# A change to a kernel

A Trainium2 kernel in raw Bass. Each change is traced through the code before it is run; then its result is given, and at the end why.

## The inputs

The reference program's inputs, by name, type and shape:

~~~text
L0_attn_x: float32 [4, 2048, 256]
L0_attn_Wqkv: float32 [768, 256]
L0_attn_bqkv: float32 [768]
L0_attn_Wpre: float32 [16, 16]
L0_attn_Wpost: float32 [16, 16]
L0_attn_Wout: float32 [256, 256]
L0_attn_bout: float32 [256]
L0_ffn_ln_gamma: float32 [256]
L0_ffn_ln_beta: float32 [256]
L0_ffn_mu: float32 [256, 16, 16]
L0_ffn_scale: float32 [1]
L0_ffn_w1: float32 [16, 256, 64]
L0_ffn_b1: float32 [16, 64]
L0_ffn_w2: float32 [16, 64, 256]
L0_ffn_b2: float32 [16, 256]
~~~

## The kernel

This version passes the check below. Parts that the changes do not touch are left out, as marked.

~~~python
from contextlib import ExitStack
import concourse.bass as bass
from concourse import mybir
import numpy as np
F32 = mybir.dt.float32
F32R = mybir.dt.float32r
F16 = mybir.dt.float16
I32 = mybir.dt.int32
ALU = mybir.AluOpType
ACT = mybir.ActivationFunctionType
X = mybir.AxisListType.X
P = 128
B, N, DIM = 4, 2048, 256
H, HD = 16, 16
HALF = HD // 2
KT = DIM // P
QI = P // H
TI = 16
NIT = N // (TI * QI)
TG = 8
GI = TG * QI
JT = N // P
# ... lines 23 to 43 stand in the diff
    with ctx:
        def sb(name, shape, dt=F32):
            return ctx.enter_context(nc.sbuf_tensor(name, shape, dt))
        def sem(name):
            return ctx.enter_context(nc.semaphore(name))
        d_x1 = nc.dram_tensor("d_x1", (B, NIT, P, DIM), F32).ap()
        d_xn = nc.dram_tensor("d_xn", (B, NIT, P, DIM), F32).ap()
# ... lines 51 to 60 stand in the diff
        at = sb("at", [P, KT, P])
        pr = sb("pr", [P, 2, N])
        ph = sb("ph", [P, 2, N], F16)
        pl = sb("pl", [P, 2, N], F16)
        rh = sb("rh", [P, P], F16)
        rl = sb("rl", [P, P], F16)
        rt = sb("rt", [P, P])
        wpre_s = sb("wpre_s", [P, H])
# ... lines 69 to 73 left out
        wout_s = sb("wout_s", [P, GQ, DIM])
# ... lines 75 to 86 left out
        rs = sb("rs", [P, 1])
        ot = sb("ot", [P, GQ, P])
# ... lines 89 to 98 left out
        colmax = sb("colmax", [P, ES])
# ... lines 100 to 112 left out
        def part(n):
            nonlocal o
            v = big[:, o:o + n]
            o += n
            return v
        cos_s, sin_s = pr[:, 0, :], pr[:, 1, :]
        phf = ph[:, :, :].rearrange("p a n -> p (a n)").bitcast(F32)
        plf = pl[:, :, :].rearrange("p a n -> p (a n)").bitcast(F32)
        wqk_s = plf[:, 0:KT * 4 * P].rearrange("p (k f) -> p k f", k=KT)
        wv_s = plf[:, KT * 4 * P:KT * (4 * P + DIM)].rearrange("p (k f) -> p k f", k=KT)
# ... lines 123 to 128 stand in the diff
        CT = part(JT * ES).rearrange("p (r e) -> p r e", r=JT)
        MB = part(ES)
        si = part(KT * DIM).rearrange("p (k d) -> p k d", k=KT)
        siT = part(KT * ES).rearrange("p (k e) -> p k e", k=KT)
        dg = part(KT * P).rearrange("p (k e) -> p k e", k=KT)
        SO = part(KT * DIM).rearrange("p (k d) -> p k d", k=KT)
        HB = part(EP * S).rearrange("p (a s) -> p a s", a=EP)
        HDg = part(EP * 2 * S).rearrange("p (a s) -> p a s", a=EP)
        Qf = Q[:, :, :].rearrange("p k n -> p (k n)")
        w1_s = Qf[:, 0:KT * E * HID].rearrange("p (k e h) -> p k e h", k=KT, e=E)
# ... lines 139 to 145 stand in the diff
        psM = ctx.enter_context(nc.psum_tensor("psM", [P, CW], F32))
        s_const = sem("s_const")
        s_setup = sem("s_setup")
        s_carry = sem("s_carry")
        s_gone = sem("s_gone")
        s_w = sem("s_w")
        s_xT = [sem("s_xT0"), sem("s_xT1")]
        s_qk = sem("s_qk")
# ... lines 154 to 159 stand in the diff
        s_A = sem("s_A")
        s_S = sem("s_S")
        s_mx = sem("s_mx")
        s_exp = sem("s_exp")
# ... lines 164 to 172 stand in the diff
        s_xb = sem("s_xb")
        s_y = sem("s_y")
        s_dv = sem("s_dv")
        s_nw = sem("s_nw")
        s_t1 = sem("s_t1")
# ... lines 178 to 190 left out
        s_CTc = sem("s_CTc")
        s_st = sem("s_st")
        s_ld = sem("s_ld")
        s_ldc = sem("s_ldc")
        s_mp = sem("s_mp")
# ... lines 196 to 203 stand in the diff
                  (gamma_s[:, :], gamma), (beta_s[:, :], beta), (scale_s[:, :], scale),
                  (mu_s[:, :, :], mu), (ident[:, :], ident_d)]
        def apart(e):
            e.sem_inc(s_carry, 1)
        def barrier(e, k):
            e.drain().then_inc(s_gone, 1)
            e.wait_ge(s_gone, 5 * k)
            apart(e)
# ... lines 212 to 224 left out
        def _(sp):
# ... lines 226 to 234 left out
            with sp.Fori(0, B) as b:
                for c in range(NC):
                    if c >= 2:
                        sp.wait_ge(s_v, b * (NC * 2) + 2 * (c - 1))
                    sp.dma_start(xT_s[c % 2], xT[b][:, :, c * CW:(c + 1) * CW]).then_inc(s_xT[c % 2], 16)
                barrier(sp, b * MEET + 2)
                def row_load(r):
                    R = b * NIT + r
                    sp.wait_ge(s_xb, R + 1)
                    sp.dma_start(xr[:, :], x[b][r]).then_inc(s_xr, 16)
                def row_stores(r):
                    R = b * NIT + r
                    sp.wait_ge(s_x1, R + 1)
                    sp.dma_start(d_x1[b][r], x1[:, :]).then_inc(s_st, 16)
                    sp.wait_ge(s_xn, R + 1)
                    sp.dma_start(d_xn[b][r], xn[:, :]).then_inc(s_st, 16)
                    sp.wait_ge(s_Lc, R + 1)
                    sp.dma_start(d_lg[b][r], lg[:, :]).then_inc(s_st, 16)
                    sp.wait_ge(s_CTc, R + 1 + 1)
                    sp.dma_start(d_ct[b][r], cT[:, :, :]).then_inc(s_st, 16)
# ... lines 255 to 288 left out
        def _(g):
# ... lines 290 to 293 left out
            with g.Fori(0, B) as b:
                for c in range(NC):
# ... lines 296 to 305 left out
                    g.tensor_tensor(Q[:, 0, n], tc, td, ALU.subtract).then_inc(s_rq, 1)
                    g.wait_ge(s_rq, base + 3)
                    g.tensor_tensor(tc, q0, sin_s[:, n], ALU.mult).then_inc(s_rq, 1)
                    g.tensor_tensor(td, q1, cos_s[:, n], ALU.mult).then_inc(s_rq, 1)
                    g.wait_ge(s_rq, base + 5)
                    g.tensor_tensor(Q[:, 1, n], tc, td, ALU.add).then_inc(s_rq, 1)
                barrier(g, b * MEET + 2)
                def premix(it, t, fresh):
                    T = (b * NIT + it) * TI + t
                    if not fresh:
                        g.wait_ge(s_S, T * NC - (TG - 1) * NC)
                    g.wait_ge(s_A, T * 3 + 1)
                    k = t % TG
                    i0 = it * (TI * QI) + t * QI
                    v = at[:, :, :].rearrange("p k (g i) -> p k g i", g=H)
                    g.tensor_tensor(v, Q[:, :, bass.ds(i0, QI)].unsqueeze(2).broadcast_to([P, KT, H, QI]),
                                    wpre_q[:, :].unsqueeze(1).unsqueeze(3).broadcast_to([P, KT, H, QI]),
                                    ALU.mult).then_inc(s_A, 1)
                    g.wait_ge(s_A, T * 3 + 1 + 1)
                    apart(g)
                    g.tensor_copy(AH[:, k, :, :], at[:, :, :]).then_inc(s_A, 1)
                    g.wait_ge(s_A, T * 3 + 2 + 1)
                    g.tensor_tensor(AL[:, k, :, :], at[:, :, :], AH[:, k, :, :].bitcast(F32),
                                    ALU.subtract).then_inc(s_A, 1)
                def add_bias(r):
                    R = b * NIT + r
                    g.wait_ge(s_xr, R * 16 + 16)
                    g.wait_ge(s_t1, R + 1)
                    g.tensor_tensor(xb[:, :], xr[:, :], bout_s[:, :], ALU.add).then_inc(s_xb, 1)
                def newton(r, k):
# ... lines 336 to 340 left out
                    for m in range(NEWTON):
# ... lines 342 to 344 left out
                        for op in ops:
                            g.wait_ge(s_nw, R * NW + n + 1)
                            apart(g)
                            op().then_inc(s_nw, 1)
                            n += 1
                        g.wait_ge(s_nw, R * NW + n + 1)
                        g.tensor_tensor(y, y, z, ALU.mult).then_inc(s_nw, 1)
                        n += 1
                    g.wait_ge(s_nw, R * NW + n + 1)
                    apart(g)
                    if k < 2:
                        g.tensor_copy(z, y).then_inc(s_root, 1)
                    else:
                        g.tensor_tensor(z, y, scale_s[:, :], ALU.mult).then_inc(s_root, 1)
# ... lines 359 to 371 stand in the diff
                barrier(g, b * MEET + 4)
        @block.scalar
        def _(a):
            barrier(a, 1)
            with a.Fori(0, B) as b:
                for c in range(NC):
                    for f in range(4):
                        a.wait_ge(s_qk, b * (4 * NC) + 4 * c + f + 1)
                        if c >= 2:
                            a.wait_ge(s_rq, b * (6 * NC) + 6 * (c - 1))
                            a.wait_ge(s_rk, b * (8 * NC) + 8 * (c - 1))
                        a.activation(raw[c % 2][:, f, :], psS[:, f, :], ACT.Identity,
                                     bias=bqk_s[:, f:f + 1]).then_inc(s_raw, 1)
                    for k, kr in enumerate((kr0, kr1)):
                        a.wait_ge(s_rk, b * (8 * NC) + 8 * c + 3 + 3 * k)
                        a.activation(KH[:, k, c * CW:(c + 1) * CW], kr, ACT.Copy).then_inc(s_kh, 1)
                barrier(a, b * MEET + 2)
                def exps(T, t, c, early):
                    cs = slice(c * CW, (c + 1) * CW)
                    if c == 0:
# ... lines 392 to 408 stand in the diff
                        a.wait_ge(s_D, (T - 1) * NC + 1)
# ... lines 410 to 421 stand in the diff
                    a.activation(xuT[:, :, :], psM[:, 0:DIM].rearrange("p (k n) -> p k n", k=KT),
                                 ACT.Copy).then_inc(s_xuTc, 1)
                def weigh(r):
                    R = b * NIT + r
                    a.wait_ge(s_nrm, R + 1)
                    a.activation(ew[:, :], lg[:, :], ACT.Exp, bias=nrm[:, 0:1], scale=1.0,
                                 accum_out=es_[:, 0:1]).then_inc(s_E, 1)
                def store_c(r):
                    R = b * NIT + r
                    a.wait_ge(s_CT, R + 1)
                    a.activation(cT[:, :, :], psM[:, 0:ES].rearrange("p (k n) -> p k n", k=KT),
                                 ACT.Copy).then_inc(s_CTc, 1)
                WORK = {ACT_SLOT["turn_u"]: turn, ACT_SLOT["weigh"]: weigh, ACT_SLOT["turn_c"]: store_c}
# ... lines 435 to 452 stand in the diff
                    for t in range(TI):
                        slot(it, t, False)
# ... lines 455 to 465 stand in the diff
                for q in range(4):
                    a.wait_ge(s_md, b * MD + MD_SUB + q + 1)
                    v = LG[:, 4 * q:4 * q + 4, :]
                    a.activation(v, v, ACT.Exp).then_inc(s_ma, 1)
                a.wait_ge(s_md, b * MD + MD_HZ)
                for e2 in range(2):
                    rows = slice(e2 * HID, (e2 + 1) * HID)
                    a.activation(HDg[rows, :, e2 * S:(e2 + 1) * S], HB[rows, :, :], ACT.Gelu)\
                        .then_inc(s_ma, 1)
# ... lines 475 to 482 stand in the diff
                            wpost_s[:, :].unsqueeze(2).broadcast_to([P, H, QI]),
                            imask_s[:, :].unsqueeze(1).broadcast_to([P, H, QI]), ALU.mult).then_inc(s_setup, 1)
            v.wait_ge(s_setup, 4)
            v.tensor_copy(rh[:, :], rt[:, :]).then_inc(s_setup, 1)
            v.wait_ge(s_setup, 5)
            v.tensor_tensor(rl[:, :], rt[:, :], rh[:, :], ALU.subtract).then_inc(s_setup, 1)
            sq = big[:, 0:KT * ES].rearrange("p (k e) -> p k e", k=KT)
            mv_, my, mz, mi = (big[:, 1024 + 256 * k:1280 + 256 * k] for k in range(4))
            mi = mi.bitcast(I32)
            v.tensor_tensor(sq, mu_s[:, :, :], mu_s[:, :, :], ALU.mult).then_inc(s_setup, 1)
            v.wait_ge(s_setup, 8)
            v.tensor_scalar(mv_, psM[:, 0:ES], NORM_EPS2, None, ALU.max).then_inc(s_setup, 1)
            n = 9
            def link(ins):
                nonlocal n
                ins.then_inc(s_setup, 1)
                n += 1
                v.wait_ge(s_setup, n)
            v.wait_ge(s_setup, 9)
            link(v.tensor_scalar(mi, mv_.bitcast(I32), 1, None, ALU.logical_shift_right))
            link(v.tensor_scalar(my.bitcast(I32), mi, -1.0, MAGIC, ALU.mult, ALU.add))
            for _ in range(NEWTON):
                link(v.tensor_tensor(mz, my, my, ALU.mult))
                link(v.tensor_tensor(mz, mz, mv_, ALU.mult))
                link(v.tensor_scalar(mz, mz, -0.5, 1.5, ALU.mult, ALU.add))
                link(v.tensor_tensor(my, my, mz, ALU.mult))
            link(v.tensor_tensor(mu_s[:, :, :], mu_s[:, :, :], my.unsqueeze(1).broadcast_to([P, KT, ES]), ALU.mult))
            barrier(v, 1)
            with v.Fori(0, B) as b:
                v.memset(colmax[:, :], LOW).then_inc(s_dv, 1)
                for c in range(NC):
                    n_ = slice(c * CW, (c + 1) * CW)
# ... lines 515 to 524 stand in the diff
                    if c >= 1:
                        v.wait_ge(s_rk, base)
                    v.tensor_tensor(ta, k0, cos_s[:, n_], ALU.mult).then_inc(s_rk, 1)
                    v.tensor_tensor(tb, k1, sin_s[:, n_], ALU.mult).then_inc(s_rk, 1)
                    v.wait_ge(s_rk, base + 2)
                    v.tensor_tensor(kr0, ta, tb, ALU.subtract).then_inc(s_rk, 1)
                    v.wait_ge(s_rk, base + 3)
                    v.tensor_tensor(ta, k0, sin_s[:, n_], ALU.mult).then_inc(s_rk, 1)
                    v.tensor_tensor(tb, k1, cos_s[:, n_], ALU.mult).then_inc(s_rk, 1)
                    v.wait_ge(s_rk, base + 5)
                    v.tensor_tensor(kr1, ta, tb, ALU.add).then_inc(s_rk, 1)
                    for k, kr in enumerate((kr0, kr1)):
                        v.wait_ge(s_kh, b * (2 * NC) + 2 * c + k + 1)
                        v.wait_ge(s_rk, base + 6)
                        v.tensor_tensor(KL[:, k, n_], kr, KH[:, k, n_].bitcast(F32),
                                        ALU.subtract).then_inc(s_rk, 1)
                barrier(v, b * MEET + 2)
                def chunk_max(T, c):
                    v.wait_ge(s_S, T * NC + c + 1)
                    if c == 0:
                        v.wait_ge(s_mx, T * 5 + 1)
                    v.tensor_reduce(mx[:, c:c + 1], psS[:, c, :], X, ALU.max).then_inc(s_mx, 1)
                def tile_max(T):
# ... lines 548 to 579 stand in the diff
                def chain(R, ins):
                    ins.then_inc(s_dv, 1)
                    cnt[0] += 1
                    v.wait_ge(s_dv, R * DV + cnt[0] + b + 1)
                    apart(v)
                def seed(R, src, low, op):
                    chain(R, v.tensor_scalar(va[:, 0:1], src, low, None, op))
                    chain(R, v.tensor_scalar(ia[:, 0:1], va[:, 0:1].bitcast(I32), 1, None,
                                             ALU.logical_shift_right))
                    v.tensor_scalar(ya[:, 0:1].bitcast(I32), ia[:, 0:1], -1.0, MAGIC,
                                    ALU.mult, ALU.add).then_inc(s_seed, 1)
                def residual(r):
                    R = b * NIT + r
                    cnt[0] = 0
                    v.wait_ge(s_y, R + 1 + 1)
                    v.wait_ge(s_xb, R + 1 + 1)
                    v.tensor_tensor(t1[:, :], psM[:, 0:DIM], xb[:, :], ALU.add).then_inc(s_t1, 1)
                    v.wait_ge(s_t1, R + 1 + 1)
# ... lines 598 to 602 left out
                def norm1(r):
                    R = b * NIT + r
                    v.wait_ge(s_root, R * 3 + 1)
                    v.wait_ge(s_st, R * 64 + 1)
                    v.tensor_scalar(x1[:, :], t1[:, :], mv[:, 0:1], za[:, 0:1],
                                    ALU.subtract, ALU.mult).then_inc(s_x1, 1)
                    v.wait_ge(s_x1, R + 1)
                    chain(R, v.bn_stats(st[:, :], x1[:, :]))
                def norm2(r):
# ... lines 612 to 616 left out
                def shift(r):
                    R = b * NIT + r
                    v.tensor_tensor(xn[:, :], t1[:, :], beta_s[:, :], ALU.add).then_inc(s_xn, 1)
                def squares(r):
# ... lines 621 to 626 left out
                def unit(r):
                    R = b * NIT + r
                    v.wait_ge(s_root, R * 3 + 3)
                    v.tensor_scalar(xu[:, :], xn[:, :], za[:, 0:1], None, ALU.mult).then_inc(s_xu, 1)
                def keep(r):
# ... lines 632 to 635 left out
                    v.tensor_reduce(nrm[:, 0:1], lg[:, :], X, ALU.max, negate=True).then_inc(s_nrm, 1)
                def column(r):
                    R = b * NIT + r
                    chain(R, v.tensor_tensor(colmax[:, :], colmax[:, :], lg[:, :], ALU.max))
                def combine(r):
                    R = b * NIT + r
                    v.wait_ge(s_E, R + 1)
                    chain(R, v.reciprocal(er[:, 0:1], es_[:, 0:1]))
                    v.tensor_scalar(ew[:, :], ew[:, :], er[:, 0:1], None, ALU.mult).then_inc(s_C, 1)
                MID = {DVE_MID["residual"]: residual, DVE_MID["norm1"]: norm1, DVE_MID["norm2"]: norm2,
                       DVE_MID["squares"]: squares, DVE_MID["unit"]: unit, DVE_MID["keep"]: keep,
# ... lines 647 to 690 stand in the diff
                            steps[t](NIT - 1)
                assert cnt[0] == DV, cnt
                barrier(v, b * MEET + 3)
                m0 = b * MD
                v.wait_ge(s_mp, b * MP + MP_MAXT)
                v.tensor_reduce(cm, psM[:, 0:ES].rearrange("p (k n) -> p k n", k=KT), X, ALU.max).then_inc(s_md, 1)
                v.wait_ge(s_md, m0 + MD_CM)
                v.tensor_tensor(dg, ident[:, :].unsqueeze(1).broadcast_to([P, KT, P]),
                                cm.unsqueeze(2).broadcast_to([P, KT, P]), ALU.mult).then_inc(s_md, 1)
# ... lines 700 to 703 left out
                for q in range(4):
# ... lines 705 to 707 left out
                    v.tensor_tensor(w, w, MB.unsqueeze(1).broadcast_to([P, 4, ES]), ALU.subtract).then_inc(s_md, 1)
# ... lines 709 to 711 left out
                v.tensor_tensor(si, psS[:, 0:2, 0:DIM], rslot.unsqueeze(2).broadcast_to([P, KT, DIM]),
                                ALU.mult).then_inc(s_md, 1)
# ... lines 714 to 716 left out
                v.tensor_tensor(HB, psS[:, 3, 0:EP * S].rearrange("p (a s) -> p a s", a=EP),
                                b1_s.unsqueeze(2).broadcast_to([P, EP, S]), ALU.add).then_inc(s_md, 1)
                v.memset(HDg, 0.0).then_inc(s_md, 1)
                v.wait_ge(s_mp, b * MP + MP_SO)
                v.tensor_tensor(SO, psP[:, :, 0:DIM], b2_s, ALU.add).then_inc(s_md, 1)
                v.wait_ge(s_ldc, b * 64 + 64)
                for r in range(JT):
                    v.wait_ge(s_mp, b * MP + MP_SO + r + 1)
                    v.tensor_tensor(X1[:, r, :], psS[:, r % 4, 0:DIM], X1[:, r, :], ALU.add).then_inc(s_md, 1)
                    v.wait_ge(s_md, m0 + MD_ROW + 2 * r + 1)
                    v.bn_stats(sts[:, r, :], X1[:, r, :]).then_inc(s_md, 1)
# ... lines 728 to 730 left out
                for r in range(JT):
                    last = v.bn_aggr(mv2[:, r, :], sts[:, r, :])
                last.then_inc(s_md, 1)
# ... lines 734 to 736 left out
                def step(ins):
# ... lines 738 to 757 left out
        def _(pe):
            pe.wait_ge(s_setup, 7)
            for k in range(KT):
                mm = pe.matmul(psM[:, 0:ES], ones[:, :], big[:, k * ES:(k + 1) * ES], start=k == 0, stop=k == KT - 1)
            mm.then_inc(s_setup, 1)
            barrier(pe, 1)
            with pe.Fori(0, B) as b:
                pe.wait_ge(s_w, b * 64 + 64)
                for c in range(NC):
                    xc = xT_s[c % 2]
                    pe.wait_ge(s_xT[c % 2], b * (8 * NC) + 16 * (c // 2) + 16)
                    for f in range(4):
                        if c >= 1:
                            pe.wait_ge(s_raw, b * (4 * NC) + 4 * (c - 1) + f + 1)
                        for k in range(KT):
                            mm = pe.matmul(psS[:, f, :], wqk_s[:, k, f * P:(f + 1) * P], xc[:, k, :],
                                           start=k == 0, stop=k == KT - 1)
                        mm.then_inc(s_qk, 1)
                    for h in range(2):
                        if c >= 1:
                            pe.wait_ge(s_vc, b * (2 * NC) + 2 * (c - 1) + h + 1)
                        for j in range(2):
                            for k in range(KT):
                                j0 = (2 * h + j) * P
                                mm = pe.matmul(psP[:, h, j * DIM:(j + 1) * DIM], xc[:, k, j0:j0 + P],
                                               wv_s[:, k, :], start=k == 0, stop=k == KT - 1)
                        mm.then_inc(s_v, 1)
                barrier(pe, b * MEET + 2)
                def scores(T, t, c, fresh):
                    k8 = t % TG
                    if c == 0:
                        pe.wait_ge(s_A, T * 3 + 3 + 1)
                    if not fresh:
                        pe.wait_ge(s_exp, (T - 1) * NC + c + 1 + 1)
                    n = 0
                    for A_, K_ in ((AH, KH), (AL, KH), (AH, KL)):
                        for k in range(KT):
                            mm = pe.matmul(psS[:, c, :], A_[:, k8, k, :], K_[:, k, c * CW:(c + 1) * CW],
# ... lines 796 to 805 stand in the diff
                        pe.matmul(o_, ph[:, t % 2, cs], rh[:, :], start=True, stop=False)
                        pe.matmul(o_, ph[:, t % 2, cs], rl[:, :], start=False, stop=False)
                        mm = pe.matmul(o_, pl[:, t % 2, cs], rh[:, :], start=False, stop=True)
                    mm.then_inc(s_D, 1)
# ... lines 810 to 822 stand in the diff
                def y(r):
                    R = b * NIT + r
                    pe.wait_ge(s_oc, R * 2 + 2 + 1)
                    pe.wait_ge(s_CTc, R + 1)
                    for q in range(GQ):
                        mm = pe.matmul(psM[:, 0:DIM], ot[:, q, :], wout_s[:, q, :], start=q == 0, stop=q == GQ - 1)
                    mm.then_inc(s_y, 1)
                def turn_u(r):
                    R = b * NIT + r
                    pe.wait_ge(s_xu, R + 1)
                    for k in range(KT):
                        mm = pe.transpose(psM[:, k * P:(k + 1) * P], xu[:, k * P:(k + 1) * P], ident[:, :])
                    mm.then_inc(s_xuT, 1)
                def logits(r):
                    R = b * NIT + r
                    pe.wait_ge(s_xuTc, R + 1)
                    for k in range(KT):
                        mm = pe.matmul(psM[:, 0:ES], xuT[:, k, :], mu_s[:, k, :], start=k == 0, stop=k == KT - 1)
                    mm.then_inc(s_L, 1)
                def turn_c(r):
                    R = b * NIT + r
                    pe.wait_ge(s_C, R + 1)
                    for k in range(KT):
                        mm = pe.transpose(psM[:, k * P:(k + 1) * P], ew[:, k * P:(k + 1) * P], ident[:, :])
                    mm.then_inc(s_CT, 1)
                WORK = {PE_SLOT["y"]: y, PE_SLOT["turn_u"]: turn_u, PE_SLOT["logits"]: logits,
                        PE_SLOT["turn_c"]: turn_c}
# ... lines 850 to 865 stand in the diff
                    for t in range(TI):
                        slot(it, t, False)
                        if t in WORK:
                            WORK[t](it - 1)
                Tl = (b * NIT + NIT) * TI
                for t in range(2):
                    for c in range(NC):
                        turn(Tl - 2 + t, t, c)
# ... lines 874 to 878 left out
                for k in range(KT):
                    mm = pe.transpose(psM[:, k * P:(k + 1) * P], colmax[:, k * P:(k + 1) * P], ident[:, :])
                mm.then_inc(s_mp, 1)
                pe.wait_ge(s_md, b * MD + MD_DG)
                for k in range(KT):
                    mm = pe.matmul(psM[:, k * P:(k + 1) * P], ones[:, :], dg[:, k, :], start=True, stop=True)
                mm.then_inc(s_mp, 1)
                for r in range(JT):
                    if r % 4 == 0:
                        pe.wait_ge(s_ma, b * MA + r // 4 + 1)
                    for k in range(KT):
                        mm = pe.matmul(psS[:, k, 0:DIM + 1], LG[:, r, k * P:(k + 1) * P], XN[:, r, :],
                                       start=r == 0, stop=r == JT - 1)
                mm.then_inc(s_mp, 1)
                pe.wait_ge(s_md, b * MD + MD_SI)
                for k in range(KT):
                    for h in range(KT):
                        o0 = h * ES + k * P
                        mm = pe.transpose(psS[:, 2, o0:o0 + P], si[:, k, h * P:(h + 1) * P], ident[:, :])
                mm.then_inc(s_mp, 1)
                pe.wait_ge(s_md, b * MD + MD_SIT)
                for e in range(E):
                    e2, a_ = e % 2, e // 2
                    for k in range(KT):
                        mm = pe.matmul(psS[e2 * HID:(e2 + 1) * HID, 3, a_ * S:(a_ + 1) * S],
                                       w1_s[:, k, e, :], siT[:, k, e * S:(e + 1) * S],
                                       start=k == 0, stop=k == KT - 1)
                mm.then_inc(s_mp, 1)
                pe.wait_ge(s_ma, b * MA + MA)
                for a_ in range(EP):
                    w = a_ % 4
                    mm = pe.matmul(psP[32 * w:32 * w + 32, a_ // 4, 0:DIM], HDg[:, a_, :], w2_s[:, a_, :],
                                   start=True, stop=True)
                mm.then_inc(s_mp, 1)
                pe.wait_ge(s_md, b * MD + MD_SO)
                pe.wait_ge(s_ldc, b * 64 + 64)
                for r in range(JT):
                    if r >= 4:
                        pe.wait_ge(s_md, b * MD + MD_ROW + 2 * (r - 4) + 1)
                    for k in range(KT):
                        mm = pe.matmul(psS[:, r % 4, 0:DIM], CT[:, r, k * P:(k + 1) * P], SO[:, k, :],
                                       start=k == 0, stop=k == KT - 1)
                    mm.then_inc(s_mp, 1)
# ... lines 922 to 930 left out
def kernel(**inputs):
    import concourse.bacc as bacc
    from concourse.bass_utils import run_bass_kernel_spmd as run
    a = {k[3:]: np.asarray(v) for k, v in inputs.items()}
    wq = a["attn_Wqkv"]
    order = (np.arange(H)[:, None] * HD + np.arange(HALF)[None, :]).reshape(-1)
    rows = np.concatenate([order, order + HALF, DIM + order, DIM + order + HALF])
    def halves(m):
        return m.reshape(KT, P, -1).transpose(1, 0, 2)
# ... lines 940 to 947 stand in the diff
        wqk=halves(wq[rows].T), wv=halves(wq[2 * DIM:].T),
        bqk=a["attn_bqkv"][rows].reshape(4, P).T, bv=wide(a["attn_bqkv"][2 * DIM:]),
        wpre=np.repeat(a["attn_Wpre"].T, HALF, axis=0), wpost=np.repeat(a["attn_Wpost"].T, QI, axis=0),
        imask=np.tile(np.eye(QI, dtype=np.float32), (H, 1)),
        wout=wo, bout=wide(a["attn_bout"]), gamma=wide(a["ffn_ln_gamma"]), beta=wide(a["ffn_ln_beta"]),
        mu=halves(a["ffn_mu"].reshape(DIM, ES)), scale=wide(a["ffn_scale"]),
        w1=a["ffn_w1"].transpose(1, 0, 2).reshape(KT, P, E, HID).transpose(1, 0, 2, 3),
        b1=a["ffn_b1"].reshape(EP, P).T, w2=a["ffn_w2"].reshape(EP, P, DIM).transpose(1, 0, 2),
# ... lines 956 to 965 left out
~~~

## The check

Each version is built for the chip and then run in the instruction-level simulator with its race detector on. The run must end, and the outputs must be finite and agree with the reference within bounds. A version can fail by a data race, a semaphore race, a deadlock, NaN or inf, wrong values, a read of memory that it has not written, or a refusal by the build. The simulator fills memory that was never written with NaN and refuses most reads of bytes that still belong to an earlier tile. The race detector takes semaphore waits and drains, with what follows from them, as order. Queue order serves between TensorE's matmuls and transposes, except in the row-tile case below; on another engine it does not order a compute instruction's write after an earlier compute instruction's read, whatever the distance. It also counts as data races, when nothing orders them, two engines on one PSUM bank and 32-partition quadrant, reads included; two matmuls from different row tiles of one tiling mode into one bank and quadrant; and two Pool instructions in which different Q7 cores both read or both write the same 16 partitions, the cores being counted from each operand's start partition. A wait on an engine's compute instruction covers its earlier compute instructions. Most reads of SBUF or PSUM bytes last written under another tensor's name are refused, padding included.

## Change 1, to the kernel above

~~~diff
--- before.py
+++ after.py
@@ -23,21 +23,25 @@
 NC = 4
 CW = N // NC
 JC = JT // NC
+LC = 2
+NL = LC * CW
 GQ = H // 4
 E, S, HID = 16, 16, 64
 ES = E * S
 EP = E // 2
-PSCALE = 4096.0
+PSCALE = 1024.0
 LN_EPS = 1e-5
 NORM_EPS2 = 1e-24
 MAGIC = 1597463007.0
 LOW = -3.0e38
 NEWTON = 3
+ORDER = (("scores", 0), ("scores", 1), ("turn", 0), ("scores", 2), ("turn", 1), ("scores", 3),
+         ("turn", 2), ("turn", 3))
 PE_SLOT = dict(y=2, turn_u=11, logits=12, turn_c=15)
 ACT_SLOT = dict(turn_u=11, weigh=13, turn_c=15)
 DVE_MID = dict(residual=3, norm1=5, norm2=7, squares=8, unit=10, keep=13, combine=14)
 DVE_END = dict(stats1=3, stats2=5, shift=7, colmax=13)
-POOL_SLOT = dict(bias=2, root1=9, root2=11, root3=14)
+POOL_SLOT = dict(bias=1, root1=3, root2=5, root3=8)
 def seq_layer(nc, x, xT, wqk, wv, bqk, bv, wpre, wpost, imask, wout, bout, gamma, beta, mu, scale,
               w1, b1, w2, b2, cos_t, sin_t, ident_d, out):
     ctx = ExitStack()
@@ -51,10 +55,10 @@
         d_lg = nc.dram_tensor("d_lg", (B, NIT, P, ES), F32).ap()
         d_ct = nc.dram_tensor("d_ct", (B, NIT, P, KT, P), F32).ap()
         big = sb("big", [P, JT * H * GI])
-        PT = big[:, :].rearrange("p (j g i) -> p j g i", j=JT, g=H)
+        PT = big[:, :].bitcast(F16).rearrange("p (j g s i) -> p j g s i", j=JT, g=H, s=2)
         KH = sb("KH", [P, KT, N], F32R)
         KL = sb("KL", [P, KT, N], F32R)
-        V = sb("V", [P, JT, DIM])
+        V = sb("V", [P, JT, H, 2, HD], F16)
         Q = sb("Q", [P, KT, N])
         AH = sb("AH", [P, TG, KT, P], F32R)
         AL = sb("AL", [P, TG, KT, P], F32R)
@@ -123,6 +127,7 @@
         xT_s = [phf[:, i * KT * CW:(i + 1) * KT * CW].rearrange("p (k n) -> p k n", k=KT) for i in range(2)]
         raw = [part(4 * CW).rearrange("p (o n) -> p o n", o=4) for _ in range(2)]
         ta, tb, tc, td, kr0, kr1 = [part(CW) for _ in range(6)]
+        vb = part(2 * DIM).rearrange("p (j g d) -> p j g d", j=2, g=H)
         o = 0
         XN = part(JT * (DIM + 1)).rearrange("p (r d) -> p r d", r=JT)
         LG = part(JT * ES).rearrange("p (r e) -> p r e", r=JT)
@@ -139,7 +144,7 @@
         w2_s = Qf[:, KT * E * HID:KT * E * HID + EP * DIM].rearrange("p (a d) -> p a d", a=EP)
         b2_s = part(KT * DIM).rearrange("p (k d) -> p k d", k=KT)
         b1_s, cm, rslot = part(EP), part(KT), part(KT)
-        X1 = V
+        X1 = V[:, :, :, :, :].rearrange("p j g s d -> p j (g s d)").bitcast(F32)
         psS = ctx.enter_context(nc.psum_tensor("psS", [P, NC, CW], F32))
         psP = ctx.enter_context(nc.psum_tensor("psP", [P, 2, CW], F32))
         psO = ctx.enter_context(nc.psum_tensor("psO", [P, CW], F32))
@@ -154,6 +159,8 @@
         s_raw = sem("s_raw")
         s_v = sem("s_v")
         s_vc = sem("s_vc")
+        s_vh = sem("s_vh")
+        s_vl = sem("s_vl")
         s_rk = sem("s_rk")
         s_kh = sem("s_kh")
         s_rq = sem("s_rq")
@@ -164,9 +171,10 @@
         s_rs = sem("s_rs")
         s_ph = sem("s_ph")
         s_pl = sem("s_pl")
+        s_plg = sem("s_plg")
         s_D = sem("s_D")
-        s_evD = sem("s_evD")
-        s_evA = sem("s_evA")
+        s_mh = sem("s_mh")
+        s_ml = sem("s_ml")
         s_F = sem("s_F")
         s_oc = sem("s_oc")
         s_xr = sem("s_xr")
@@ -196,8 +204,8 @@
         s_md = sem("s_md")
         s_ma = sem("s_ma")
         s_out = sem("s_out")
-        FROM_ONE = [s_A, s_rs, s_pl, s_D, s_F, s_y, s_mx, s_exp, s_ph,
-                    s_evD, s_evA, s_oc, s_CTc, s_t1, s_xb, s_st, s_nw]
+        FROM_ONE = [s_A, s_rs, s_pl, s_plg, s_D, s_F, s_y, s_mx, s_exp, s_ph,
+                    s_mh, s_ml, s_oc, s_CTc, s_t1, s_xb, s_st, s_nw]
         block = ctx.enter_context(nc.Block())
         CONSTS = [(wpre_s[:, :], wpre), (wpost_s[:, :], wpost), (imask_s[:, :], imask), (bqk_s[:, :], bqk),
                   (bv_s[:, :], bv), (wout_s[:, :, :], wout), (bout_s[:, :], bout),
@@ -359,13 +367,31 @@
                 WORK = {POOL_SLOT["bias"]: add_bias, POOL_SLOT["root1"]: lambda r: newton(r, 0),
                         POOL_SLOT["root2"]: lambda r: newton(r, 1),
                         POOL_SLOT["root3"]: lambda r: newton(r, 2)}
+                def low(T, t, early):
+                    g.wait_ge(s_ph, T * 2 + 2 + 1)
+                    if not early:
+                        g.wait_ge(s_D, (T - 1) * NC + 1)
+                    apart(g)
+                    g.scalar_tensor_tensor(out=pl[:, t % 2, NL:N], in0=pr[:, t % 2, NL:N], scalar=rs[:, 0:1],
+                                           in1=ph[:, t % 2, NL:N], op0=ALU.mult, op1=ALU.subtract)\
+                        .then_inc(s_plg, 1)
+                for t in range(TG):
+                    premix(0, t, True)
                 for t in range(TI):
-                    premix(0, t, t < TG)
-                with g.Fori(1, NIT) as it:
+                    premix(0, t + TG, False)
+                    low(b * (NIT * TI) + t, t, t < 2)
+                with g.Fori(1, NIT - 1) as it:
                     for t in range(TI):
-                        premix(it, t, False)
+                        premix(it, t + TG, False)
+                        low((b * NIT + it) * TI + t, t, False)
                         if t in WORK:
                             WORK[t](it - 1)
+                for t in range(TI):
+                    if t + TG < TI:
+                        premix(NIT - 1, t + TG, False)
+                    low((b * NIT + NIT - 1) * TI + t, t, False)
+                    if t in WORK:
+                        WORK[t](NIT - 2)
                 for t in sorted(WORK):
                     WORK[t](NIT - 1)
                 barrier(g, b * MEET + 3)
@@ -392,17 +418,18 @@
                         a.wait_ge(s_mx, T * 5 + 5 + 1)
                         a.wait_ge(s_rs, T * 3 + 1)
                         if not early:
-                            a.wait_ge(s_pl, (T - 1) * 2 + 1)
+                            a.wait_ge(s_pl, T - 1 + 1)
+                            a.wait_ge(s_plg, T - 1 + 1)
                     a.activation(pr[:, t % 2, cs], psS[:, c, :], ACT.Exp, bias=nmax[:, 0:1], scale=1.0,
                                  accum_out=sums[:, c:c + 1]).then_inc(s_exp, 1)
-                def evac(T, t, c, Gd):
+                def mixed_high(T, t, c, Gd):
                     a.wait_ge(s_D, T * NC + c + 1 + 1)
-                    if t % TG == 0:
+                    if t % TG == 0 and c == 0:
                         a.wait_ge(s_F, Gd + 1)
                     i0 = (t % TG) * QI
-                    a.activation(PT[:, c * JC:(c + 1) * JC, :, i0:i0 + QI],
-                                 psP[:, 1, :].rearrange("p (j g i) -> p j g i", j=JC, g=H),
-                                 ACT.Copy).then_inc(s_evA, 1)
+                    a.activation(PT[:, c * JC:(c + 1) * JC, :, 0, i0:i0 + QI],
+                                 psP[:, c % 2, :].rearrange("p (j g i) -> p j g i", j=JC, g=H),
+                                 ACT.Copy).then_inc(s_mh, 1)
                 def highs(T, t, early):
                     a.wait_ge(s_rs, T * 3 + 3 + 1)
                     if not early:
@@ -410,12 +437,6 @@
                     for h in range(2):
                         hs = slice(h * N // 2, (h + 1) * N // 2)
                         a.activation(ph[:, t % 2, hs], pr[:, t % 2, hs], ACT.Copy, scale=rs[:, 0:1]).then_inc(s_ph, 1)
-                def out_copy(Gd, half, R):
-                    a.wait_ge(s_F, Gd + 1 + 1)
-                    a.wait_ge(s_y, R + 1)
-                    a.activation(ot[:, :, half * GI:(half + 1) * GI],
-                                 psO[:, 0:GQ * GI].rearrange("p (q i) -> p q i", q=GQ),
-                                 ACT.Copy, scale=1.0 / PSCALE).then_inc(s_oc, 1)
                 def turn(r):
                     R = b * NIT + r
                     a.wait_ge(s_xuT, R + 1)
@@ -435,18 +456,18 @@
                 def slot(it, t, first):
                     T = (b * NIT + it) * TI + t
                     early = first and t < 2
-                    tp, Gp = (t - 2) % TI, (b * NIT + it) * 2 + (t - 2) // TG
-                    if not early:
-                        evac(T - 2, tp, 1, Gp)
+                    def mixed(d, c):
+                        if not (first and t < d):
+                            mixed_high(T - d, (t - d) % TI, c, (b * NIT + it) * 2 + (t - d) // TG)
                     exps(T, t, 0, early)
                     exps(T, t, 1, early)
                     exps(T, t, 2, early)
-                    if not early:
-                        evac(T - 2, tp, 3, Gp)
+                    mixed(2, 2)
                     exps(T, t, 3, early)
+                    mixed(2, 3)
                     highs(T, t, early)
-                    if tp % TG == TG - 1 and not early:
-                        out_copy(Gp, tp // TG, b * NIT + it - tp // TG)
+                    mixed(1, 0)
+                    mixed(1, 1)
                 for t in range(TI):
                     slot(0, t, True)
                 with a.Fori(1, NIT) as it:
@@ -455,11 +476,8 @@
                         if t in WORK:
                             WORK[t](it - 1)
                 Tl = (b * NIT + NIT) * TI
-                Gl = (b + 1) * (NIT * 2)
-                for t in (2, 1):
-                    evac(Tl - t, TI - t, 1, 0)
-                    evac(Tl - t, TI - t, 3, 0)
-                out_copy(Gl - 1, 1, b * NIT + NIT - 1)
+                for t, c in ((2, 2), (2, 3), (1, 0), (1, 1), (1, 2), (1, 3)):
+                    mixed_high(Tl - t, TI - t, c, 0)
                 for t in sorted(WORK):
                     WORK[t](NIT - 1)
                 barrier(a, b * MEET + 3)
@@ -475,8 +493,8 @@
                 barrier(a, b * MEET + 4)
         @block.vector
         def _(v):
-            v.memset(psO[:, :], 0.0).then_inc(s_setup, 1)
             v.wait_ge(s_const, 16 * len(CONSTS))
+            v.tensor_scalar(wout_s[:, :, :], wout_s[:, :, :], 1.0 / PSCALE, None, ALU.mult).then_inc(s_setup, 1)
             v.wait_ge(s_setup, 2)
             v.tensor_scalar(wpre_q[:, :], wpre_s[:, :], float(HD) ** -0.5, None, ALU.mult).then_inc(s_setup, 1)
             v.tensor_tensor(rt[:, :].rearrange("p (g i) -> p g i", g=H),
@@ -515,10 +533,18 @@
                     v.wait_ge(s_w, b * 64 + 64)
                     for h in range(2):
                         v.wait_ge(s_v, b * (2 * NC) + 2 * c + h + 1)
-                        v.tensor_tensor(V[:, JC * c + 2 * h:JC * c + 2 * h + 2, :],
+                        n_v = b * (2 * NC) + 2 * c + h
+                        if 2 * c + h >= 1:
+                            v.wait_ge(s_vl, n_v)
+                        v.tensor_tensor(vb.rearrange("p j g d -> p j (g d)"),
                                         psP[:, h, :].rearrange("p (j d) -> p j d", j=2),
                                         bv_s[:, :].unsqueeze(1).broadcast_to([P, 2, DIM]),
                                         ALU.add).then_inc(s_vc, 1)
+                        vh, vl = (V[:, JC * c + 2 * h:JC * c + 2 * h + 2, :, s_, :] for s_ in range(2))
+                        v.wait_ge(s_vc, n_v + 1)
+                        v.tensor_copy(vh, vb).then_inc(s_vh, 1)
+                        v.wait_ge(s_vh, n_v + 1)
+                        v.tensor_tensor(vl, vb, vh, ALU.subtract).then_inc(s_vl, 1)
                     v.wait_ge(s_raw, b * (4 * NC) + 4 * c + 4)
                     base = b * (8 * NC) + 8 * c
                     k0, k1 = raw[c % 2][:, 2, :], raw[c % 2][:, 3, :]
@@ -548,32 +574,36 @@
                     v.wait_ge(s_mx, T * 5 + 4 + 1)
                     v.wait_ge(s_exp, T * NC + 1)
                     v.tensor_reduce(nmax[:, 0:1], mx[:, :], X, ALU.max, negate=True).then_inc(s_mx, 1)
-                def evac(T, t, c, Gd):
-                    v.wait_ge(s_D, T * NC + c + 1 + 1)
-                    if t % TG == 0:
-                        v.wait_ge(s_F, Gd + 1)
+                def mixed_low(T, t, c):
+                    v.wait_ge(s_mh, T * NC + c + 1 + 1)
                     i0 = (t % TG) * QI
-                    v.tensor_copy(PT[:, c * JC:(c + 1) * JC, :, i0:i0 + QI],
-                                  psP[:, c % 2, :].rearrange("p (j g i) -> p j g i", j=JC, g=H))\
-                        .then_inc(s_evD, 1)
+                    js = slice(c * JC, (c + 1) * JC)
+                    v.tensor_tensor(PT[:, js, :, 1, i0:i0 + QI],
+                                    psP[:, c % 2, :].rearrange("p (j g i) -> p j g i", j=JC, g=H),
+                                    PT[:, js, :, 0, i0:i0 + QI], ALU.subtract).then_inc(s_ml, 1)
+                def out_copy(Gd, half, R):
+                    v.wait_ge(s_F, Gd + 1 + 1)
+                    v.wait_ge(s_y, R + 1)
+                    o_ = psO[:, :].rearrange("p (q s i) -> p q s i", q=GQ, s=2)
+                    v.tensor_tensor(ot[:, :, half * GI:(half + 1) * GI], o_[:, :, 0, :], o_[:, :, 1, :],
+                                    ALU.add).then_inc(s_oc, 1)
                 def recip(T):
                     v.wait_ge(s_exp, T * NC + NC + 1)
                     v.wait_ge(s_ph, T * 2 + 1)
-                    v.wait_ge(s_pl, T * 2 + 1)
+                    v.wait_ge(s_pl, T + 1)
+                    v.wait_ge(s_plg, T + 1)
                     v.tensor_reduce(tot[:, 0:1], sums[:, :], X, ALU.add).then_inc(s_rs, 1)
                     v.wait_ge(s_rs, T * 3 + 1 + 1)
                     v.reciprocal(rec[:, 0:1], tot[:, 0:1]).then_inc(s_rs, 1)
                     v.wait_ge(s_rs, T * 3 + 2 + 1)
                     v.tensor_scalar(rs[:, 0:1], rec[:, 0:1], PSCALE, None, ALU.mult).then_inc(s_rs, 1)
-                def low(T, t, h, early):
-                    hs = slice(h * N // 2, (h + 1) * N // 2)
-                    v.wait_ge(s_ph, T * 2 + h + 1 + 1)
-                    if h == 0:
-                        v.wait_ge(s_rs, T * 3 + 3 + 1)
-                        if not early:
-                            v.wait_ge(s_D, (T - 1) * NC + 1)
-                    v.scalar_tensor_tensor(out=pl[:, t % 2, hs], in0=pr[:, t % 2, hs], scalar=rs[:, 0:1],
-                                           in1=ph[:, t % 2, hs], op0=ALU.mult, op1=ALU.subtract)\
+                def low(T, t, early):
+                    v.wait_ge(s_ph, T * 2 + 1 + 1)
+                    v.wait_ge(s_rs, T * 3 + 3 + 1)
+                    if not early:
+                        v.wait_ge(s_D, (T - 1) * NC + 1)
+                    v.scalar_tensor_tensor(out=pl[:, t % 2, 0:NL], in0=pr[:, t % 2, 0:NL], scalar=rs[:, 0:1],
+                                           in1=ph[:, t % 2, 0:NL], op0=ALU.mult, op1=ALU.subtract)\
                         .then_inc(s_pl, 1)
                 DV = 15
                 cnt = [0]
@@ -647,44 +677,47 @@
                        DVE_MID["combine"]: combine}
                 END = {DVE_END["stats1"]: stats, DVE_END["stats2"]: stats, DVE_END["shift"]: shift,
                        DVE_END["colmax"]: column}
-                def slot(it, t, first, work, last=False):
+                def slot(it, t, first, work):
                     T = (b * NIT + it) * TI + t
-                    tp, Gp = (t - 2) % TI, (b * NIT + it) * 2 + (t - 2) // TG
-                    if not (first and t < 2):
-                        evac(T - 2, tp, 0, Gp)
-                    chunk_max(T, 3)
-                    tile_max(T)
+                    Gp = (b * NIT + it) * 2 + (t - 3) // TG
+                    def mixed(d, c):
+                        if not (first and t < d):
+                            mixed_low(T - d, (t - d) % TI, c)
+                    chunk_max(T, 0)
+                    mixed(3, 2)
                     if not (first and t < 1):
-                        low(T - 1, (t - 1) % TI, 0, first and t < 3)
-                    if not (first and t < 2):
-                        evac(T - 2, tp, 2, Gp)
+                        recip(T - 1)
+                    chunk_max(T, 1)
+                    mixed(3, 3)
+                    if (t - 3) % TG == TG - 1 and not (first and t < 3):
+                        out_copy(Gp, (t - 3) % TI // TG, b * NIT + it - (1 if t < 3 else 0))
                     if work is not None and t in MID:
                         MID[t](work)
                     if not (first and t < 1):
-                        low(T - 1, (t - 1) % TI, 1, first and t < 3)
-                    if not last:
-                        chunk_max(T + 1, 0)
-                    recip(T)
-                    if not last:
-                        chunk_max(T + 1, 1)
-                        chunk_max(T + 1, 2)
+                        low(T - 1, (t - 1) % TI, first and t < 3)
+                    chunk_max(T, 2)
+                    mixed(2, 0)
+                    chunk_max(T, 3)
+                    tile_max(T)
+                    mixed(2, 1)
                     if work is not None and t in END:
                         END[t](work)
-                for c in range(NC - 1):
-                    chunk_max(b * (NIT * TI), c)
                 for t in range(TI):
                     slot(0, t, True, None)
                 with v.Fori(1, NIT - 1) as it:
                     for t in range(TI):
                         slot(it, t, False, it - 1)
                 for t in range(TI):
-                    slot(NIT - 1, t, False, NIT - 2, last=t == TI - 1)
+                    slot(NIT - 1, t, False, NIT - 2)
                 Tl = (b * NIT + NIT) * TI
-                low(Tl - 1, TI - 1, 0, False)
-                low(Tl - 1, TI - 1, 1, False)
+                for c in (2, 3):
+                    mixed_low(Tl - 3, TI - 3, c)
+                recip(Tl - 1)
+                low(Tl - 1, TI - 1, False)
                 for t in (2, 1):
-                    evac(Tl - t, TI - t, 0, 0)
-                    evac(Tl - t, TI - t, 2, 0)
+                    for c in range(NC):
+                        mixed_low(Tl - t, TI - t, c)
+                out_copy((b + 1) * (NIT * 2) - 1, 1, b * NIT + NIT - 1)
                 for t in range(TI):
                     for steps in (MID, END):
                         if t in steps:
@@ -796,10 +829,13 @@
                                            start=n == 0, stop=n == 5)
                             n += 1
                     mm.then_inc(s_S, 1)
-                def turn(T, t, c):
-                    if c % 2 == 0:
-                        pe.wait_ge(s_pl, T * 2 + c // 2 + 1 + 1)
-                    pe.wait_ge((s_evD, s_evA)[c % 2], T * 2 + c // 2 + 1)
+                def turn(T, t, c, fresh=False):
+                    if c == 0:
+                        pe.wait_ge(s_pl, T + 1 + 1)
+                    if c == LC:
+                        pe.wait_ge(s_plg, T + 1 + 1)
+                    if not fresh:
+                        pe.wait_ge(s_ml, T * NC + c - 2 + 1 + 1)
                     for j in range(JC):
                         cs = slice((c * JC + j) * P, (c * JC + j + 1) * P)
                         o_ = psP[:, c % 2, j * P:(j + 1) * P]
@@ -810,13 +846,13 @@
                 def output(Tn, Gd):
                     pe.wait_ge(s_oc, Gd + 1)
                     for c in range(NC):
-                        pe.wait_ge((s_evD, s_evA)[c % 2], Tn * 2 - 1 + c // 2 + 1)
+                        pe.wait_ge(s_ml, Tn * NC - NC + c + 1 + 1)
                         for j in range(c * JC, (c + 1) * JC):
                             for q in range(GQ):
                                 for w in range(4):
                                     g_ = 4 * q + w
-                                    mm = pe.matmul(psO[32 * w:32 * w + HD, q * GI:(q + 1) * GI],
-                                                   V[:, j, g_ * HD:(g_ + 1) * HD], PT[:, j, g_, :],
+                                    mm = pe.matmul(psO[32 * w:32 * w + 32, q * P:(q + 1) * P],
+                                                   V[:, j, g_, :, :], PT[:, j, g_, :, :],
                                                    start=j == 0 and q == 0, stop=j == JT - 1,
                                                    skip_group_check=True, tile_position=(0, 32 * w))
                     mm.then_inc(s_F, 1)
@@ -850,16 +886,13 @@
                 def slot(it, t, first):
                     T = (b * NIT + it) * TI + t
                     G = (b * NIT + it) * 2
-                    for c in range(NC - 1):
-                        scores(T, t, c, first and t == 0)
-                    if not (first and t < 2):
-                        turn(T - 2, t, 0)
-                    scores(T, t, NC - 1, first and t == 0)
-                    if not (first and t < 2):
-                        for c in range(1, NC):
-                            turn(T - 2, t, c)
-                        if (t - 1) % TG == 0:
-                            output(T - 1, G + (t - 2) // TG)
+                    for step, c in ORDER:
+                        if step == "scores":
+                            scores(T, t, c, first and t == 0)
+                        elif not (first and t < 2):
+                            turn(T - 2, t, c, first and t == 2 and c < 2)
+                    if (t - 1) % TG == 0 and not (first and t < 2):
+                        output(T - 1, G + (t - 2) // TG)
                 for t in range(TI):
                     slot(0, t, True)
                 with pe.Fori(1, NIT) as it:
@@ -940,8 +973,8 @@
     def wide(v):
         return np.broadcast_to(v.reshape(1, -1), (P, v.size))
     cos_t, sin_t = _tables()
-    wo = np.zeros((P, GQ, DIM), np.float32)
-    wo.reshape(4, 32, GQ, DIM)[:, 0:HD] = a["attn_Wout"].T.reshape(GQ, 4, HD, DIM).transpose(1, 2, 0, 3)
+    wo = np.tile(a["attn_Wout"].T.reshape(GQ, 4, 1, HD, DIM).transpose(1, 2, 3, 0, 4), (1, 2, 1, 1, 1))
+    wo = wo.reshape(P, GQ, DIM)
     arrays = dict(
         x=a["attn_x"].reshape(B, NIT, P, DIM),
         xT=a["attn_x"].transpose(0, 2, 1).reshape(B, KT, P, N).transpose(0, 2, 1, 3),
~~~

### Trace

1. Hunks in order.
- Constants: `LC = 2`, `NL = 1024`, PSCALE 1024, PE `ORDER`, and new Pool slots.
- PT becomes F16 high/low planes over `big`. V becomes F16 `[P, JT, H, 2, HD]`, `vb` is a new part of `big`, and X1 is an F32 view of V.
- Semaphores: s_vh, s_vl, s_plg, s_mh and s_ml are added; s_evD and s_evA are removed. FROM_ONE is updated.
- Pool gets `low` for columns NL:N and runs premix eight tiles ahead.
- ACT: `evac` becomes `mixed_high`, and out_copy leaves.
- DVE: the psO memset is replaced by scaling wout. It gains the V split, `mixed_low` and out_copy, `low` is halved, and the slot is reordered.
- PE: turn waits on s_ml and s_plg, output writes 32-row tiles, and the slot follows ORDER.
- Host: `wo` is tiled over both halves.

2. Sizes. `big` holds 16*16*64 = 16384 words. The setup-phase parts use 2*2048 + 6*512 + 512 = 7680, so `vb` fits. As F16, PT has 16*16*2*64 = 32768 elements, exactly the same bytes. V per partition is 16*16*2*16*2 = 16384 bytes, and X1 as F32 is 16*256*4 = 16384 bytes. These agree.

3. Does the removed psO memset leave unwritten rows? Each output matmul now writes `psO[32 * w:32 * w + 32, q * P:(q + 1) * P]`. With w 0..3 and q 0..3 that covers 128 rows by 512 columns, so out_copy reads only written bytes. The increment count is kept too: one s_setup increment replaces another.

4. Premix counts in Pool. The prologue makes 8, `it` 0..14 make 16 each, and the tail makes 8, for a total of 256 = NIT*TI. `k = t % TG` and `i0` stay correct for t up to 23. Premix of tile T+8 waits s_S for (T+1)*4, that is, scores of tiles 0..T. That protects the AH/AL slot being reused.

5. Pool work slots. Could `low` ahead of newton block the roots? At slot 3, `low(3)` needs highs(3), which needs recip(3) in DVE slot 4. The seed comes from DVE slot 3's end step. norm1 is in DVE slot 5, behind recip(4), which wants s_plg only through tile 3. Pool does low(3) before root1, so no cycle is seen. Slots 5/7 and 8/10 have the same shape.

6. psP reuse. turn(T,c) waits `s_ml` for `T*NC + c - 2 + 1 + 1`. From a start of 1, that is reached when mixed_low number T*4+c-2 has finished. This is the last user of bank c%2, and its own wait on s_mh puts mixed_high before it. In steady state, turn(T-2,0) in PE slot T wants mixed_low(T-3,2). DVE issues that in slot T after chunk_max(T,0), which needs scores(T,0). ORDER puts scores 0 and 1 before turn 0, so this closes. turn(T-2,1) wants mixed_low(T-3,3), behind chunk_max(T,1), which is also issued already.

7. Later in the slot, turn(T-2,2) wants mixed_low(T-2,0). DVE has it after chunk_max(T,2), and PE has scores 2 before turn 1. turn(T-2,3) wants mixed_low(T-2,1), after chunk_max(T,3) and tile_max; scores 3 precedes turn 2. PE slot T's turns can therefore all finish.

8. Output is the next consumer. With b = 0 and it = 0, `(t - 1) % TG == 0` first holds unskipped at t = 9, so PE calls output(8, 0) at the end of slot 9. Its wait is `pe.wait_ge(s_ml, Tn * NC - NC + c + 1 + 1)`. For Tn = 8 this gives 30, 31, 32 and 33 for c = 0..3, meaning mixed_low(7,c) is finished.

9. Where does DVE issue mixed_low(7,2)? In DVE slot 9 the calls are mixed(3,2) = (6,2), mixed(3,3) = (6,3), mixed(2,0) = (7,0) and mixed(2,1) = (7,1). At its end s_ml is 1 + 28 + 2 = 31. mixed_low(7,2) is mixed(3,2) of slot 10, placed after `chunk_max(T, 0)` with T = 10. chunk_max waits `s_S` for 10*4 + 0 + 1 = 41.

10. s_S starts at 0 (it is absent from FROM_ONE), and only scores raises it, four per tile. PE slots 0..9 bring it to 40. The 41st comes from scores(10,0) in PE slot 10, after output(8, 0) in program order. Output's c = 0 and c = 1 waits are met at 30 and 31. Its c = 2 wait for 32 holds PE, and DVE waits for 41. No other engine raises s_ml or s_S, so a cycle is closed on every schedule.

11. Could the start value rescue it? turn(2,2) requires 2*4 + 2 = 10, reached by 1 plus nine mixed_lows, through (2,0). That matches a start of one. The old code did evac of tile T-2 inside DVE slot T without needing scores(T+1), so the same output position was safe then. The new three-slot lag for chunks 2 and 3 breaks it.

12. Remaining place: out_copy on VectorE takes `o_[:, :, 0, :]` and `o_[:, :, 1, :]`, both from psO. The Trainium skill's PSUM page says a VectorE instruction may take one tensor input from PSUM; with two, the second reads as zeros with no error. The low-plane product would be lost on the chip. First, though, out_copy(0) needs output(8, 0), which never completes. Whether a builder check refuses it cannot be told from the code.

13. GpSimd's new `low` touches only pr, ph, rs and pl in SBUF, so the PSUM ban is respected. It writes columns 1024..2047 while DVE writes 0..1023, so the two are disjoint. Its s_D wait covers PE's earlier reads of that pl slot.

14. Weighing: the PE/DVE cycle at tile 9/10 is certain and comes in the first batch. The double PSUM operand would be met first only if the build rejects it. The forecast is a deadlock: PE at output's s_ml ≥ 32, DVE at s_S ≥ 41.

Verdict before the run: it deadlocks (chance of passing: 3 in 100).

### Result

The version was refused by the build.

~~~text
ValueError: I-551: Engine Pool is invalid for TensorScalarPtr instruction. Must be DVE. A scalar_tensor_tensor runs only on the Vector engine (DVE), and the compiler refuses the program. Use nc.vector.scalar_tensor_tensor
  line 996, in kernel: seq_layer(nc, out=out, **args)
  line 296, in seq_layer: @block.gpsimd
  line 382, in _: low(b * (NIT * TI) + t, t, t < 2)
  line 375, in low: g.scalar_tensor_tensor(out=pl[:, t % 2, NL:N], in0=pr[:, t % 2, NL:N], scalar=rs[:, 0:1],
~~~

## Trying a fix

The message refuses Pool's `g.scalar_tensor_tensor` in the new `low(T, t, early)`: that instruction runs only on the Vector engine. Step 13 checked memory spaces only. The repair must keep columns `NL:N` on Pool. Two `tensor_tensor` calls do so: multiply `pr` in place by broadcast `rs`, wait on a new semaphore, then subtract `ph`. Both `s_ph` increments precede the first, so ACT's reads are finished; `exps` rewrites that slot only after `s_plg`. No other printed call has this slip.
Two faults behind it are mended too. As steps 8 to 10 show, `output(8, 0)` and `chunk_max(10, 0)` wait on each other; running `mixed(3, 2)` and `mixed(3, 3)` first opens that cycle. Step 12's `out_copy` has two PSUM inputs; `tensor_reduce` over the plane axis has one.

~~~diff
--- before.py
+++ after.py
@@ -173,4 +173,5 @@
         s_pl = sem("s_pl")
         s_plg = sem("s_plg")
+        s_plm = sem("s_plm")
         s_D = sem("s_D")
         s_mh = sem("s_mh")
@@ -373,7 +374,9 @@
                         g.wait_ge(s_D, (T - 1) * NC + 1)
                     apart(g)
-                    g.scalar_tensor_tensor(out=pl[:, t % 2, NL:N], in0=pr[:, t % 2, NL:N], scalar=rs[:, 0:1],
-                                           in1=ph[:, t % 2, NL:N], op0=ALU.mult, op1=ALU.subtract)\
-                        .then_inc(s_plg, 1)
+                    g.tensor_tensor(pr[:, t % 2, NL:N], pr[:, t % 2, NL:N],
+                                    rs[:, 0:1].broadcast_to([P, N - NL]), ALU.mult).then_inc(s_plm, 1)
+                    g.wait_ge(s_plm, T + 1)
+                    g.tensor_tensor(pl[:, t % 2, NL:N], pr[:, t % 2, NL:N], ph[:, t % 2, NL:N],
+                                    ALU.subtract).then_inc(s_plg, 1)
                 for t in range(TG):
                     premix(0, t, True)
@@ -585,7 +588,6 @@
                     v.wait_ge(s_F, Gd + 1 + 1)
                     v.wait_ge(s_y, R + 1)
-                    o_ = psO[:, :].rearrange("p (q s i) -> p q s i", q=GQ, s=2)
-                    v.tensor_tensor(ot[:, :, half * GI:(half + 1) * GI], o_[:, :, 0, :], o_[:, :, 1, :],
-                                    ALU.add).then_inc(s_oc, 1)
+                    o_ = psO[:, :].rearrange("p (q s i) -> p q i s", q=GQ, s=2)
+                    v.tensor_reduce(ot[:, :, half * GI:(half + 1) * GI], o_, X, ALU.add).then_inc(s_oc, 1)
                 def recip(T):
                     v.wait_ge(s_exp, T * NC + NC + 1)
@@ -684,10 +686,10 @@
                         if not (first and t < d):
                             mixed_low(T - d, (t - d) % TI, c)
+                    mixed(3, 2)
+                    mixed(3, 3)
                     chunk_max(T, 0)
-                    mixed(3, 2)
                     if not (first and t < 1):
                         recip(T - 1)
                     chunk_max(T, 1)
-                    mixed(3, 3)
                     if (t - 3) % TG == TG - 1 and not (first and t < 3):
                         out_copy(Gp, (t - 3) % TI // TG, b * NIT + it - (1 if t < 3 else 0))
~~~

Pool keeps its half with instructions it already runs, and `s_plm` rises once per tile from zero, matching `T + 1`. `mixed_low(7, 3)` now needs only ACT slot 9 before `highs`, and PE slot 9's turns, so `output(8, 0)` can finish. The reduce sums the same two planes. No SBUF is added. Risks are the mixed F32 and F16 inputs on Pool, the multi-dimensional matmul operands of `output`, and a fault in left-out lines. A pass is more likely than not. Chance of passing: 66 in 100.

The patched version passed the check.

The run confirms that all hunks together pass; it tested no hunk alone, and the patched version was not run on a chip. The patch cures the refusal and keeps Pool's half, giving up the fused call and `chunk_max(T, 0)` ahead of both `mixed(3, ...)` calls. "Step 13 checked memory spaces only": it also checked columns and `s_D`. "needs only ACT slot 9": those `exps` also wait for Vector's `tile_max(9)`.

## Why change 1 failed

The rule that decides comes from the build's message; before the change both halves of `low` were issued on `v`, which protected these lines. No wait or buffer plays a part in the refusal. The other two faults are read from the code, since no version that holds them was run. An in-order engine must not wait for a result that another engine issues only behind that engine's own later work. By the Trainium skill's PSUM page, a Vector instruction may take at most one tensor input from PSUM.

On a chip. The build refuses this version, so no program exists and nothing reaches a chip.

The trace in hindsight. Step 13 went wrong. It passed the new Pool `low` because it "touches only pr, ph, rs and pl in SBUF", and went on to the overlap and the `s_D` wait, but not to whether Pool may run the instruction. The elementwise Pool calls printed elsewhere are `tensor_tensor` or `tensor_copy`, and the removed `low` was on `v`, so the moved opcode was visible.

The cycle in steps 8 to 11 recounts correctly, but it could act only after a build, and the failing version was never run. The patched version does not have it: `mixed(3, 2)` and `mixed(3, 3)` now come before `chunk_max(T, 0)`. Step 12's two PSUM inputs also stood in the failing version, and the patched version has a one-input `tensor_reduce` there. Step 14 ranked a run-time cycle first without settling the build.

To carry over. When a change moves an instruction from one engine to another, check that the new engine may run that very opcode, scalar operand included, before tracing its waits. A `scalar_tensor_tensor` moved from Vector to Pool is refused by the build whatever its buffers and order.
